# Graph convolution with residual, then a top-2 mixture-of-experts feed-forward layer

A Trainium2 kernel in raw Bass, and a series of changes to it. Each change is traced through the code, then its result is given.

The first phase normalises 16 token tiles, multiplies them by `W` and the adjacency held in `arena`, and adds the residual into `x1`. A routing loop then computes logits, top-2 experts and gates for each tile, and Pool scatters each token row into its experts' regions of the DRAM tensor `xs`, while ACT and DVE split the expert weights into fp16 high and low parts that overwrite `arena`. DVE turns the token counts into the tables `etab` and `rtab`, and padding rows follow the tokens in each expert's region. A loop over `NT` = 39 row tiles, unrolled by `U` = 4, loads rows on SP, runs `up` and `down` on PE, Gelu on ACT and the splits on DVE, and Pool adds the results into `out`. Every engine runs its own stream and is ordered by counted semaphores; several buffers, such as `g` and `hs` inside `stage[:, 0]`, alias earlier ones.

## The inputs

The reference program's inputs, by name, type and shape:

~~~text
x: float32 [2048, 256]
adj: float32 [2048, 2048]
L0_gnn_W: float32 [256, 256]
L0_gnn_b: float32 [256]
L0_ffn_gate_w: float32 [256, 8]
L0_ffn_gate_b: float32 [8]
L0_ffn_w1: float32 [8, 256, 1024]
L0_ffn_b1: float32 [8, 1024]
L0_ffn_w2: float32 [8, 1024, 256]
L0_ffn_b2: float32 [8, 256]
~~~

## The kernel

This version passes the check below.

~~~python
from contextlib import ExitStack
import concourse.bass as bass
from concourse import mybir
F32, F16, BF16 = mybir.dt.float32, mybir.dt.float16, mybir.dt.bfloat16
I32, U32 = mybir.dt.int32, mybir.dt.uint32
ACT, ALU, AX = mybir.ActivationFunctionType, mybir.AluOpType, mybir.AxisListType
P = 128
N, D, H, E, TOPK = 2048, 256, 1024, 8, 2
T = N // P
KD = D // P
HT = H // P
NT = TOPK * T + E - 1
REGION = N + P
EMPTY = E * REGION
ROW = D + E + 1
GATE0, IDCOL = D, D + E
EPS = 1e-5
XSCALE = 2.0 ** 11
EXPO_UNIT = 1 << 23
U = 4
EARLY = 4
ORDER = [0, 4, 1, 5, 2, 6, 3, 7, 8, 9, 10, 11, 12, 13, 14, 15]
BANKS = [0, 4, 0, 4, 1, 4, 1, 4, 0, 1, 4, 0, 1, 4, 0, 1]
HALF = [0, 0, 1, 0, 0, 0, 1, 0, 0, 0, 0, 0, 0, 0, 0, 0]
PREP = [0, 2, 1, 3, 4, 5, 6, 7]
XG = 4
RB = 3
LOOPS = NT // U
WCOLS = KD * H
def build(nc, t):
    ctx = ExitStack()
    with ctx:
        def sb(name, shape, dt=F32):
            return ctx.enter_context(nc.sbuf_tensor(name, shape, dt))
        def sem(name):
            return ctx.enter_context(nc.semaphore(name))
        arena = sb("arena", [P, T * N])
        Y = sb("Y", [P, T, D])
        stage = sb("stage", [P, 2, 2, WCOLS])
        b2r = sb("b2r", [P, E, D])
        gnnb = sb("gnnb", [P, D])
        W = sb("W", [P, KD, D])
        gw = sb("gw", [P, KD, E])
        gb = sb("gb", [P, E])
        b1 = sb("b1", [P, E, HT])
        xn = sb("xn", [P, 2, D])
        xnT = sb("xnT", [P, 2, D])
        nmr = sb("nmr", [P, T])
        x1 = sb("x1", [P, 2, D])
        row = sb("row", [P, RB, ROW])
        red = sb("red", [P, 2, P])
        scratch = sb("scratch", [P, WCOLS // 2])
        pad = sb("pad", [P, ROW])
        warm = sb("warm", [P, 1])
        identf = sb("identf", [P, P])
        identh = sb("identh", [P, P], F16)
        onesf = sb("onesf", [P, P])
        onesb = sb("onesb", [P, P], BF16)
        before = sb("before", [P, P], BF16)
        iota8 = sb("iota8", [P, E])
        eoff = sb("eoff", [P, E])
        tokid = sb("tokid", [P, T])
        iotat = sb("iotat", [P, NT])
        stats = sb("stats", [P, T, 6])
        mv = sb("mv", [P, T, 2])
        veps = sb("veps", [P, T])
        rstd = sb("rstd", [P, T])
        deg = sb("deg", [P, T])
        dmax = sb("dmax", [P, T])
        dpow = sb("dpow", [P, T])
        halves = sb("halves", [P, T])
        dinv = sb("dinv", [P, T])
        stats2 = sb("stats2", [P, 2, 6])
        mv2 = sb("mv2", [P, 2, 2])
        veps2 = sb("veps2", [P, 2, 1])
        rstd2 = sb("rstd2", [P, 2, 1])
        lg = sb("lg", [P, 2, E])
        top8 = sb("top8", [P, 2, E])
        idx8 = sb("idx8", [P, E], U32)
        idxf = sb("idxf", [P, 2])
        oh = sb("oh", [P, 2, TOPK, E])
        mask = sb("mask", [P, 2, E], BF16)
        cum = sb("cum", [P, T + 1, E], BF16)
        negm = sb("negm", [P, 2, 1])
        ex = sb("ex", [P, 2, E])
        sumex = sb("sumex", [P, 2, 1])
        rsum = sb("rsum", [P, 2, 1])
        base = sb("base", [P, E])
        tmp8 = sb("tmp8", [P, TOPK, E])
        slotf = sb("slotf", [P, TOPK])
        slot = sb("slot", [P, RB, TOPK], U32)
        ss = sb("ss", [P, E, 3])
        nsum = sb("nsum", [P, 3])
        ntmp = sb("ntmp", [P, 1])
        mexp = sb("mexp", [P, 3], I32)
        inv = sb("inv", [P, 3], I32)
        sc = sb("sc", [P, E, 3], I32)
        inv1 = sb("inv1", [P, E])
        inv2 = sb("inv2", [P, E])
        tl = sb("tl", [P, 6, E])
        tli = sb("tli", [P, 2, E], I32)
        etab = sb("etab", [1, NT], I32)
        rtab = sb("rtab", [1, NT], I32)
        ptab = sb("ptab", [1, E], I32)
        idu = sb("idu", [P, U, 1], U32)
        gs = sb("gs", [P, 2, 1])
        PS = ctx.enter_context(nc.psum_tensor("PS", [P, 8, 512], F32))
        halfwords = arena[:, :].bitcast(F16).rearrange("p (e w n) -> p e w n", e=E, w=2)
        w1v = halfwords[:, :, 0, :]
        w2v = halfwords[:, :, 1, :]
        def region(s):
            return PS[:, BANKS[s], HALF[s] * D:(HALF[s] + 1) * D]
        def turned(b):
            return PS[:, 2 + b, 0:D]
        def psum_Y(b):
            return PS[:, 4 + b, 0:D]
        def psum_sum(i):
            return PS[:, 6 + i % 2, 0:1]
        psum_norm, psum_rank = PS[:, 5, 0:3], PS[:, 7, 0:E]
        psum_logits, psum_count = PS[:, 6, 0:E], PS[:, 6, E:2 * E]
        def psum_h(h):
            return PS[:, h // 2, (h % 2) * P:(h % 2 + 1) * P]
        junk = scratch[:, :].bitcast(BF16)
        cmp = scratch[0:1, 0:2 * E * NT].rearrange("p (q e t) -> p q e t", q=2, e=E)
        xflat = stage[:, 0, :, :].rearrange("p q n -> p (q n)")
        x_all = xflat.rearrange("p (t d) -> p t d", d=D)
        yflat = Y[:, :, :].rearrange("p t d -> p (t d)")
        g = xflat[:, 0:2 * H].rearrange("p (b n) -> p b n", b=2)
        hs = xflat[:, 2 * H:4 * H].bitcast(F16).rearrange("p (b q n) -> p b q n", b=2, q=2)
        xrow = yflat[:, 0:U * ROW].rearrange("p (b n) -> p b n", b=U)
        y0 = U * ROW
        xT = yflat[:, y0:y0 + 2 * D].bitcast(F16).rearrange("p (b n) -> p b n", b=2)
        yout = yflat[:, y0 + 2 * D:y0 + 4 * D].rearrange("p (b n) -> p b n", b=2)
        yb = yflat[:, y0 + 4 * D:y0 + 6 * D].rearrange("p (b n) -> p b n", b=2)
        lin = W[:, 0, :]
        tt = lin[0:1, 0:6 * NT].rearrange("p (q t) -> p q t", q=6)
        xs = nc.dram_tensor("xs", (EMPTY + P, ROW), F32).ap()
        out = t["out"]
        x_in = [sem(f"x_in{g}") for g in range(XG)]
        small_in, late_in = sem("small_in"), sem("late_in")
        again_in = [sem("again_in0"), sem("again_in1")]
        adj_in = [sem(f"adj_in{i}") for i in range(T)]
        w_in = [[sem("w1_in0"), sem("w2_in0")], [sem("w1_in1"), sem("w2_in1")]]
        const_chain, consts = sem("const_chain"), sem("consts")
        dve_chain = sem("dve_chain")
        veps_ready, rstd_ready, nmr_ready = sem("veps_ready"), sem("rstd_ready"), sem("nmr_ready")
        xn_ready, xnT_psum, xnT_ready = sem("xn_ready"), sem("xnT_psum"), sem("xnT_ready")
        Y_psum, Y_ready = sem("Y_psum"), sem("Y_ready")
        red_ready, rowsum_ready = sem("red_ready"), sem("rowsum_ready")
        deg_ready, deg_pow, dinv_ready = sem("deg_ready"), sem("deg_pow"), sem("dinv_ready")
        agg_ready, lin_done, x1_ready, x1_stored = (
            sem("agg_ready"), sem("lin_done"), sem("x1_ready"), [sem("x1_stored0"), sem("x1_stored1")])
        veps2_ready, rstd2_ready = sem("veps2_ready"), sem("rstd2_ready")
        logits_psum, logits_read = sem("logits_psum"), sem("logits_read")
        cum_ready, rank_psum, rank_read = sem("cum_ready"), sem("rank_psum"), sem("rank_read")
        negm_ready, exp_ready = sem("negm_ready"), sem("exp_ready")
        row_hi, slot_ready = sem("row_hi"), sem("slot_ready")
        scattered = [sem(f"scattered{b}") for b in range(RB)]
        squares, norm_psum, norm_sum = sem("squares"), sem("norm_psum"), sem("norm_sum")
        scale_ready, hi_ready, lo_ready = sem("scale_ready"), sem("hi_ready"), sem("lo_ready")
        ptab_psum, ptab_ready = sem("ptab_psum"), sem("ptab_ready")
        count_psum, tables, pads_in = sem("count_psum"), sem("tables"), sem("pads_in")
        xrow_in = [sem(f"xrow_in{j}") for j in range(U)]
        xT_psum, xT_ready = sem("xT_psum"), sem("xT_ready")
        h_psum, g_ready, h_hi, h_split = sem("h_psum"), sem("g_ready"), sem("h_hi"), sem("h_split")
        y_psum, yb_ready, y_half, y_ready = (
            sem("y_psum"), sem("yb_ready"), sem("y_half"), sem("y_ready"))
        added = sem("added")
        pool_step = sem("pool_step")
        act_step, dve_step = sem("act_step"), sem("dve_step")
        block = ctx.enter_context(nc.Block())
        def tiles(body):
            def run(eng):
                for j in range(U):
                    body(0, j)
                with eng.Fori(1, LOOPS) as u:
                    for j in range(U):
                        body(u, j)
                for j in range(NT - U * LOOPS):
                    body(LOOPS, j)
            return run
        def later(u, j, n):
            u, j = u + (j + n) // U, (j + n) % U
            if isinstance(u, int) and U * u + j >= NT:
                return None
            return u, j
        @block.sync
        def _(sp):
            G = T // XG
            for i in range(T):
                if i < XG:
                    sp.dma_start(x_all[:, i * G:(i + 1) * G, :],
                                 t["x"][:, i * G:(i + 1) * G, :]).then_inc(x_in[i], 16)
                sp.dma_start(arena[:, i * N:(i + 1) * N], t["adjT"][i]).then_inc(adj_in[i], 16)
            sp.dma_start(b2r[:, :, :], t["b2"]).then_inc(late_in, 16)
            sp.wait_ge(consts, 1)
            sp.dma_start(xs[EMPTY:EMPTY + P, :], pad[:, :]).then_inc(pads_in, 16)
            sp.dma_start(out[N:N + P, :], pad[:, 0:D]).then_inc(pads_in, 16)
            def load_weights(n, q):
                if n == 1:
                    sp.wait_ge(xn_ready, T)
                if n >= 2:
                    sp.wait_ge(lo_ready, 2 * (n - 2) + q + 1)
                sp.dma_start(stage[:, (n + 1) % 2, q, :], t[("w1", "w2")[q]][PREP[n]])\
                  .then_inc(w_in[n % 2][q], 16)
            def load_x(s):
                sp.dma_start(x1[:, s % 2, :], t["x"][:, ORDER[s], :]).then_inc(again_in[s % 2], 16)
            load_x(0)
            load_x(1)
            for n in range(2):
                for q in range(2):
                    load_weights(n, q)
            for s in range(T):
                sp.wait_ge(x1_ready, s + 1)
                i = ORDER[s]
                sp.dma_start(out[i * P:(i + 1) * P, :], x1[:, s % 2, :])\
                  .then_inc(x1_stored[s % 2], 16)
                if s >= 1 and s + 1 < T:
                    sp.wait_ge(x1_stored[(s + 1) % 2], 16 * ((s + 1) // 2))
                    sp.wait_ge(xn_ready, T + s)
                    load_x(s + 1)
                if s >= 2 and s // 2 + 1 < E:
                    load_weights(s // 2 + 1, s % 2)
            sp.wait_ge(ptab_ready, 1)
            for e in range(E):
                r = sp.value_load(ptab[0:1, e:e + 1], min_val=0, max_val=EMPTY - 2 * P)
                sp.dma_start(xs[bass.ds(r, 2 * P), :].rearrange("(q p) w -> p q w", q=2),
                             pad[:, :].unsqueeze(1).to_broadcast([P, 2, ROW]))\
                  .then_inc(pads_in, 16)
            sp.wait_ge(tables, 1)
            sp.wait_ge(pads_in, 16 * (E + 2))
            for b in range(RB):
                sp.wait_ge(scattered[b], 16 * TOPK * len(range(b, T, RB)))
            sp.wait_ge(agg_ready, T)
            def load_rows(u, j):
                if not (isinstance(u, int) and u == 0):
                    sp.wait_ge(added, (u - 1) * U * 16 + (j + 1) * 16)
                r = sp.value_load(rtab[0:1, bass.ds(u * U + j, 1)], min_val=0, max_val=EMPTY)
                sp.dma_start(xrow[:, j, :], xs[bass.ds(r, P), :]).then_inc(xrow_in[j], 16)
            tiles(load_rows)(sp)
        @block.gpsimd
        def _(pool):
            n = [0]
            def link(ins):
                n[0] += 1
                ins.then_inc(const_chain, 1)
                pool.wait_ge(const_chain, n[0])
            pool.memset(identf[:, :], 0.0)
            pool.memset(identh[:, :], 0.0)
            pool.memset(onesf[:, :], 1.0)
            pool.memset(onesb[:, :], 1.0)
            pool.memset(before[:, :], 0.0)
            pool.memset(halves[:, :], -0.5)
            pool.memset(cum[:, 0, :], 0.0)
            link(pool.memset(pad[:, :], 0.0))
            for m in (identf, identh):
                pool.affine_select(out=m[:, :], in_=m[:, :], compare_op=ALU.not_equal, fill=1.0,
                                   base=0, pattern=[[-1, P]], channel_multiplier=1)
            pool.affine_select(out=before[:, :], in_=before[:, :], compare_op=ALU.is_ge, fill=1.0,
                               base=0, pattern=[[-1, P]], channel_multiplier=1)
            def iota(o, pattern, b, m):
                return pool.iota(o, pattern=pattern, base=b, channel_multiplier=m,
                                 allow_small_or_imprecise_dtypes=True)
            iota(iota8[:, :], [[1, E]], 0, 0)
            iota(eoff[:, :], [[REGION, E]], 0, 0)
            iota(tokid[:, :], [[P, T]], 0, 1)
            iota(iotat[:, :], [[1, NT]], 0, 0)
            iota(pad[:, IDCOL:IDCOL + 1], [[0, 1]], N, 1).then_inc(consts, 1)
            def power(o, v):
                return pool.tensor_tensor(o, v, halves[:, 0:v.shape[1]], ALU.pow)
            pool.wait_ge(consts, 1)
            G = T // XG
            for i in range(T):
                if i < XG:
                    pool.wait_ge(veps_ready, i + 1)
                    power(rstd[:, i * G:(i + 1) * G], veps[:, i * G:(i + 1) * G])\
                        .then_inc(rstd_ready, 1)
                pool.wait_ge(deg_ready, i + 1)
                power(dpow[:, i:i + 1], dmax[:, i:i + 1]).then_inc(deg_pow, 1)
            for s in range(T + 2):
                if s < T:
                    pool.wait_ge(veps2_ready, s + 1)
                    power(rstd2[:, s % 2, :], veps2[:, s % 2, :]).then_inc(rstd2_ready, 1)
                if s >= 2:
                    pool.wait_ge(slot_ready, s - 1)
                    b = (s - 2) % RB
                    if s == T + 1:
                        pool.wait_ge(pads_in, 16 * (E + 2))
                    for k in range(TOPK):
                        pool.indirect_dma_start(
                            xs[:, :], bass.IndirectOffsetOnAxis(ap=slot[:, b, k:k + 1], axis=0),
                            row[:, b, :], None).then_inc(scattered[b], 16)
            for b in range(2):
                pool.wait_ge(x1_stored[b], 16 * T // 2)
            def add_rows(u, j):
                first = isinstance(u, int) and u == 0 and j == 0
                if not first:
                    pool.wait_ge(added, (u * U + j) * 16)
                    pool.sem_inc(pool_step, 1)
                pool.wait_ge(y_ready, u * U + j + 1)
                pool.sem_inc(pool_step, 1)
                pool.indirect_dma_start(
                    out[:, :], bass.IndirectOffsetOnAxis(ap=idu[:, j, :], axis=0),
                    yout[:, j % 2, :], None, compute_op=ALU.add).then_inc(added, 16)
            tiles(add_rows)(pool)
            pool.wait_ge(added, 16 * NT)
        @block.scalar
        def _(act):
            for dst, src in ((W, "W"), (gw, "gate_w"), (b1, "b1")):
                act.dma_start(dst[:, :, :], t[src]).then_inc(small_in, 16)
            for dst, src in ((gb, "gate_b"), (gnnb, "gnn_b")):
                act.dma_start(dst[:, :], t[src]).then_inc(small_in, 16)
            def copy_xnT(n):
                act.wait_ge(xnT_psum, n + 1)
                if n >= 2:
                    if n - 2 < T:
                        act.wait_ge(Y_psum, n - 1)
                    else:
                        act.wait_ge(logits_psum, n - T - 1)
                act.activation(xnT[:, n % 2, :], turned(n % 2), ACT.Copy).then_inc(xnT_ready, 1)
            def copy_Y(i):
                act.wait_ge(Y_psum, i + 1)
                act.wait_ge(dinv_ready, i + 1)
                act.activation(Y[:, i, :], psum_Y(i % 2), ACT.Copy, scale=dinv[:, i:i + 1])\
                   .then_inc(Y_ready, 1)
            def normalise_x(i):
                act.wait_ge(nmr_ready, i // (T // XG) + 1)
                if i >= 2:
                    act.wait_ge(xnT_psum, i - 1)
                act.activation(xn[:, i % 2, :], x_all[:, i, :], ACT.Identity,
                               bias=nmr[:, i:i + 1], scale=rstd[:, i:i + 1]).then_inc(xn_ready, 1)
            normalise_x(0)
            for i in range(T + 2):
                if i + 1 < T:
                    normalise_x(i + 1)
                if i < T:
                    copy_xnT(i)
                if i >= 2:
                    copy_Y(i - 2)
            def square_sum(n, q):
                act.wait_ge(w_in[n % 2][q], 16 * (n // 2 + 1))
                if n or q:
                    act.wait_ge(squares, 3 * n + q)
                act.activation(junk, stage[:, (n + 1) % 2, q, :], ACT.Square,
                               accum_out=ss[:, n, q:q + 1]).then_inc(squares, 1)
                if q == 1:
                    act.wait_ge(squares, 3 * n + 2)
                    act.activation(junk[:, 0:HT], b1[:, PREP[n], :], ACT.Square,
                                   accum_out=ss[:, n, 2:3]).then_inc(squares, 1)
            def hi_part(n, q):
                e = PREP[n]
                w2 = w2v[:, e, :].rearrange("p (h q d) -> p h q d", q=2, d=D)
                outs = w1v[:, e, 0:WCOLS], w2[:, :, 0, :]
                src = (stage[:, (n + 1) % 2, 0, :],
                       stage[:, (n + 1) % 2, 1, :].rearrange("p (h d) -> p h d", d=D))
                act.wait_ge(scale_ready, n + 1)
                act.wait_ge(agg_ready, min(2 * n + 2 + q, T))
                act.activation(outs[q], src[q], ACT.Copy,
                               scale=sc[:, e, q:q + 1].bitcast(F32)).then_inc(hi_ready, 1)
            act.wait_ge(small_in, 16 * 5)
            for s in range(T + 1):
                if s >= 1:
                    copy_xnT(T + s - 1)
                if s < T:
                    square_sum(s // 2, s % 2)
                if s >= 1:
                    b = (s - 1) % 2
                    act.wait_ge(negm_ready, s)
                    act.activation(ex[:, b, :], lg[:, b, :], ACT.Exp, bias=negm[:, b, :],
                                   accum_out=sumex[:, b, :]).then_inc(exp_ready, 1)
                    hi_part((s - 1) // 2, (s - 1) % 2)
            act.activation(warm[:, :], onesf[:, 0:1], ACT.Gelu)
            def copy_xT(u, j):
                act.wait_ge(xT_psum, u * U + j + 1)
                act.sem_inc(act_step, 1)
                if not (isinstance(u, int) and u * U + j < 2):
                    act.wait_ge(h_psum, HT // 2 * (u * U + j - 1))
                    act.sem_inc(act_step, 1)
                act.activation(xT[:, j % 2, :], PS[:, 6 + j % 2, 0:D].bitcast(F16), ACT.Copy)\
                   .then_inc(xT_ready, 1)
            def gelus(u, j, rows=None):
                tau = u * U + j
                e = act.value_load(etab[0:1, bass.ds(tau, 1)], min_val=0, max_val=E - 1)
                for h in range(HT):
                    if h % 2 == 0:
                        act.wait_ge(h_psum, HT // 2 * tau + h // 2 + 1)
                        act.sem_inc(act_step, 1)
                    if h == 0 and not (isinstance(u, int) and tau < 2):
                        act.wait_ge(h_split, 2 * tau - 2)
                        act.sem_inc(act_step, 1)
                    act.activation(
                        g[:, j % 2, h * P:(h + 1) * P],
                        psum_h(h), ACT.Gelu,
                        bias=b1[:, bass.ds(e, 1), h:h + 1].rearrange("p a b -> p (a b)"),
                        scale=inv1[:, bass.ds(e, 1)]).then_inc(g_ready, 1)
                    if h == HT // 2 + 1 and rows:
                        copy_xT(*rows)
            act.wait_ge(tables, 1)
            copy_xT(0, 0)
            copy_xT(0, 1)
            gelus(0, 0)
            def body(u, j):
                if nxt := later(u, j, 1):
                    gelus(*nxt, rows=later(u, j, 2))
            tiles(body)(act)
        @block.vector
        def _(dve):
            n = [0]
            def link(ins):
                n[0] += 1
                ins.then_inc(dve_chain, 1)
                dve.wait_ge(dve_chain, n[0])
            G = T // XG
            def statistics(g):
                dve.wait_ge(x_in[g], 16)
                for i in range(g * G, (g + 1) * G):
                    last = dve.bn_stats(stats[:, i, :], x_all[:, i, :])
                link(last)
                for i in range(g * G, (g + 1) * G):
                    last = dve.bn_aggr(mv[:, i, :], stats[:, i, :])
                link(last)
                dve.tensor_scalar(veps[:, g * G:(g + 1) * G], mv[:, g * G:(g + 1) * G, 1], EPS,
                                  None, ALU.add).then_inc(veps_ready, 1)
            def shift(g):
                part = slice(g * G, (g + 1) * G)
                dve.wait_ge(rstd_ready, g + 1)
                dve.scalar_tensor_tensor(nmr[:, part], mv[:, part, 0], -1.0, rstd[:, part],
                                         ALU.mult, ALU.mult).then_inc(nmr_ready, 1)
            def degree(i):
                dve.wait_ge(rowsum_ready, i + 1)
                dve.tensor_copy(deg[:, i:i + 1], psum_sum(i))
                dve.tensor_scalar(dmax[:, i:i + 1], psum_sum(i), 2.0 ** -126, None,
                                  ALU.max).then_inc(deg_ready, 1)
            def inverse_root(i):
                dve.wait_ge(deg_pow, i + 1)
                dve.scalar_tensor_tensor(dinv[:, i:i + 1], deg[:, i:i + 1], 0.0,
                                         dpow[:, i:i + 1], ALU.is_gt, ALU.mult)\
                   .then_inc(dinv_ready, 1)
            statistics(0)
            shift(0)
            for i in range(T + 2):
                if i < T:
                    dve.wait_ge(adj_in[i], 16)
                    if i >= 2:
                        dve.wait_ge(rowsum_ready, i - 1)
                    dve.tensor_reduce(
                        red[:, i % 2, :],
                        arena[:, i * N:(i + 1) * N].rearrange("p (k c) -> p c k", k=T),
                        AX.X, ALU.add).then_inc(red_ready, 1)
                if i + 1 < XG:
                    statistics(i + 1)
                if 1 <= i <= T:
                    degree(i - 1)
                if 1 <= i < XG:
                    shift(i)
                if i >= 2:
                    inverse_root(i - 2)
            dve.wait_ge(small_in, 16 * 5)
            def new_x(s):
                i, b = ORDER[s], s % 2
                dve.wait_ge(agg_ready, s + 1)
                if s == 0:
                    dve.wait_ge(dinv_ready, T)
                dve.scalar_tensor_tensor(lin, region(s), dinv[:, i:i + 1], gnnb[:, :],
                                         ALU.mult, ALU.add).then_inc(lin_done, 1)
                dve.wait_ge(lin_done, s + 1)
                dve.wait_ge(again_in[b], 16 * (s // 2 + 1))
                dve.scalar_tensor_tensor(x1[:, b, :], lin, 0.0, x1[:, b, :],
                                         ALU.max, ALU.add).then_inc(x1_ready, 1)
                dve.wait_ge(x1_ready, s + 1)
                link(dve.bn_stats(stats2[:, b, :], x1[:, b, :]))
                link(dve.bn_aggr(mv2[:, b, :], stats2[:, b, :]))
                dve.tensor_scalar(veps2[:, b, :], mv2[:, b, 1:2], EPS, None, ALU.add)\
                   .then_inc(veps2_ready, 1)
            def normalise(s):
                b = s % 2
                dve.wait_ge(rstd2_ready, s + 1)
                dve.wait_ge(xnT_psum, T + s - 1)
                dve.tensor_scalar(xn[:, b, :], x1[:, b, :], mv2[:, b, 0:1], rstd2[:, b, :],
                                  ALU.subtract, ALU.mult).then_inc(xn_ready, 1)
            def split_row(s):
                b = s % 2
                dve.wait_ge(xn_ready, T + s + 1)
                if s >= RB:
                    dve.wait_ge(scattered[s % RB], 16 * TOPK * (s // RB))
                words = row[:, s % RB, 0:D].bitcast(F16)
                dve.tensor_scalar(words[:, 0:D], xn[:, b, :], XSCALE, None, ALU.mult)\
                   .then_inc(row_hi, 1)
                dve.tensor_copy(row[:, s % RB, IDCOL:IDCOL + 1], tokid[:, ORDER[s]:ORDER[s] + 1])
                dve.wait_ge(row_hi, s + 1)
                dve.scalar_tensor_tensor(words[:, D:2 * D], xn[:, b, :], XSCALE, words[:, 0:D],
                                         ALU.mult, ALU.subtract)
            def choose(s):
                b = s % 2
                dve.wait_ge(logits_psum, s + 1)
                dve.tensor_tensor(lg[:, b, :], psum_logits, gb[:, :], ALU.add)\
                   .then_inc(logits_read, 1)
                dve.wait_ge(logits_read, s + 1)
                link(dve.max(top8[:, b, :], lg[:, b, :]))
                dve.tensor_scalar(negm[:, b, :], top8[:, b, 0:1], -1.0, None, ALU.mult)\
                   .then_inc(negm_ready, 1)
                link(dve.max_index(idx8[:, :], top8[:, b, :], lg[:, b, :]))
                link(dve.tensor_copy(idxf[:, :], idx8[:, 0:TOPK]))
                for k in range(TOPK):
                    last = dve.tensor_scalar(oh[:, b, k, :], iota8[:, :], idxf[:, k:k + 1], None,
                                             ALU.is_equal)
                link(last)
                link(dve.tensor_tensor(mask[:, b, :], oh[:, b, 0, :], oh[:, b, 1, :], ALU.add))
                dve.tensor_tensor(cum[:, s + 1, :], cum[:, s, :], mask[:, b, :], ALU.add)\
                   .then_inc(cum_ready, 1)
            def gates(s):
                b = s % 2
                dve.wait_ge(exp_ready, s + 1)
                link(dve.reciprocal(rsum[:, b, :], sumex[:, b, :]))
                dve.scalar_tensor_tensor(row[:, s % RB, GATE0:GATE0 + E], ex[:, b, :],
                                         rsum[:, b, :], mask[:, b, :], ALU.mult, ALU.mult)
            def slots(s):
                b = s % 2
                dve.wait_ge(rank_psum, s + 1)
                dve.tensor_tensor(base[:, :], psum_rank, eoff[:, :], ALU.add)\
                   .then_inc(rank_read, 1)
                dve.wait_ge(rank_read, s + 1)
                for k in range(TOPK):
                    last = dve.tensor_tensor_reduce(tmp8[:, k, :], oh[:, b, k, :], base[:, :],
                                                    1.0, 0.0, ALU.mult, ALU.add, slotf[:, k:k + 1])
                link(last)
                dve.tensor_copy(slot[:, s % RB, :], slotf[:, :]).then_inc(slot_ready, 1)
            def scales(n):
                e = PREP[n]
                dve.wait_ge(norm_psum, n + 1)
                link(dve.tensor_scalar(ntmp[:, :], psum_norm[:, 2:3], 2.0, None, ALU.mult))
                dve.tensor_copy(nsum[:, 0:2], psum_norm[:, 0:2])
                dve.scalar_tensor_tensor(nsum[:, 2:3], psum_norm[:, 0:1], 2.0 * D, ntmp[:, :],
                                         ALU.mult, ALU.add).then_inc(norm_sum, 1)
                dve.wait_ge(norm_sum, n + 1)
                link(dve.tensor_scalar(mexp[:, :], nsum[:, :].bitcast(I32), 24, None,
                                       ALU.logical_shift_right))
                dve.tensor_scalar(sc[:, e, :], mexp[:, :], -float(EXPO_UNIT),
                                  204.0 * EXPO_UNIT, ALU.mult, ALU.add).then_inc(scale_ready, 1)
                link(dve.tensor_scalar(inv[:, :], mexp[:, :], float(EXPO_UNIT),
                                       50.0 * EXPO_UNIT, ALU.mult, ALU.add))
                invf = inv[:, :].bitcast(F32)
                dve.tensor_scalar(inv1[:, e:e + 1], invf[:, 0:1], 1.0 / XSCALE, None, ALU.mult)
                dve.tensor_tensor(inv2[:, e:e + 1], invf[:, 1:2], invf[:, 2:3], ALU.mult)
            def lo_part(n, q):
                e = PREP[n]
                w2 = w2v[:, e, :].rearrange("p (h q d) -> p h q d", q=2, d=D)
                outs = w1v[:, e, WCOLS:2 * WCOLS], w2[:, :, 1, :]
                his = w1v[:, e, 0:WCOLS], w2[:, :, 0, :]
                src = (stage[:, (n + 1) % 2, 0, :],
                       stage[:, (n + 1) % 2, 1, :].rearrange("p (h d) -> p h d", d=D))
                dve.wait_ge(hi_ready, 2 * n + q + 1)
                dve.scalar_tensor_tensor(outs[q], src[q], sc[:, e, q:q + 1].bitcast(F32),
                                         his[q], ALU.mult, ALU.subtract).then_inc(lo_ready, 1)
            for s in range(T):
                new_x(s)
                if s >= 2:
                    slots(s - 2)
                if s >= 1:
                    choose(s - 1)
                normalise(s)
                if s % 2:
                    scales(s // 2)
                split_row(s)
                if s >= 1:
                    gates(s - 1)
                if 1 <= s < T - 1:
                    lo_part((s - 1) // 2, (s - 1) % 2)
                if s == T - 1:
                    dve.wait_ge(ptab_psum, 1)
                    dve.tensor_tensor(ptab[0:1, :], psum_count[0:1, :], eoff[0:1, :], ALU.add)\
                       .then_inc(ptab_ready, 1)
            slots(T - 2)
            lo_part(E - 1, 0)
            choose(T - 1)
            gates(T - 1)
            slots(T - 1)
            dve.wait_ge(count_psum, 1)
            link(dve.tensor_scalar(tli[:, 0, :], psum_count, float(P - 1), None, ALU.add))
            link(dve.tensor_scalar(tli[:, 1, :], tli[:, 0, :], P.bit_length() - 1, None,
                                   ALU.logical_shift_right))
            link(dve.tensor_copy(tl[:, 0, :], tli[:, 1, :]))
            link(dve.tensor_tensor_scan(tl[:, 1, :], onesf[:, 0:E], tl[:, 0, :], 0.0,
                                        ALU.mult, ALU.add))
            def over_tiles(v):
                return v.unsqueeze(2).to_broadcast([1, E, NT])
            link(dve.tensor_tensor(cmp[:, 0, :, :],
                                   iotat[0:1, :].unsqueeze(1).to_broadcast([1, E, NT]),
                                   over_tiles(tl[0:1, 1, :]), ALU.is_ge))
            link(dve.tensor_tensor(cmp[:, 1, :, :], cmp[:, 0, :, :], over_tiles(tl[0:1, 0, :]),
                                   ALU.mult))
            for q in range(2):
                last = dve.tensor_reduce(tt[:, q, :], cmp[:, q, :, :].rearrange("p e t -> p t e"),
                                         AX.X, ALU.add)
            link(last)
            link(dve.tensor_tensor(tt[:, 2, :], iotat[0:1, :], tt[:, 1, :], ALU.subtract))
            link(dve.tensor_scalar(tt[:, 3, :], tt[:, 2, :], float(P), None, ALU.mult))
            link(dve.scalar_tensor_tensor(tt[:, 4, :], tt[:, 0, :], float(REGION), tt[:, 3, :],
                                          ALU.mult, ALU.add))
            dve.tensor_scalar(etab[:, :], tt[:, 0, :], float(E - 1), None, ALU.min)
            dve.tensor_scalar(rtab[:, :], tt[:, 4, :], float(EMPTY), None, ALU.min)\
               .then_inc(tables, 1)
            lo_part(E - 1, 1)
            dve.wait_ge(tables, 1)
            def split(u, j, halves_):
                tau = u * U + j
                e = dve.value_load(etab[0:1, bass.ds(tau, 1)], min_val=0, max_val=E - 1)
                s = sc[:, :, :].bitcast(F32)[:, bass.ds(e, 1), 2:3].rearrange("p a b -> p (a b)")
                half = H // 2
                for q in halves_:
                    cols = slice(q * half, (q + 1) * half)
                    dve.wait_ge(g_ready, HT * tau + (q + 1) * HT // 2)
                    dve.sem_inc(dve_step, 1)
                    if q == 0 and not (isinstance(u, int) and tau < 2):
                        dve.wait_ge(y_psum, tau - 1)
                        dve.sem_inc(dve_step, 1)
                    dve.tensor_scalar(hs[:, j % 2, 0, cols], g[:, j % 2, cols], s, None,
                                      ALU.mult).then_inc(h_hi, 1)
                    dve.wait_ge(h_hi, 2 * tau + q + 1)
                    dve.sem_inc(dve_step, 1)
                    dve.scalar_tensor_tensor(hs[:, j % 2, 1, cols], g[:, j % 2, cols], s,
                                             hs[:, j % 2, 0, cols], ALU.mult, ALU.subtract)\
                       .then_inc(h_split, 1)
            def result(u, j):
                tau = u * U + j
                e = dve.value_load(etab[0:1, bass.ds(tau, 1)], min_val=0, max_val=E - 1)
                gate = xrow[:, j, GATE0:GATE0 + E][:, bass.ds(e, 1)]
                dve.wait_ge(xrow_in[j], (u + 1) * 16)
                dve.sem_inc(dve_step, 1)
                if not (isinstance(u, int) and tau < 2):
                    dve.wait_ge(added, (tau - 1) * 16)
                    dve.sem_inc(dve_step, 1)
                dve.tensor_copy(idu[:, j, :], xrow[:, j, IDCOL:IDCOL + 1])
                dve.tensor_tensor(gs[:, j % 2, :], gate, inv2[:, bass.ds(e, 1)], ALU.mult)
                dve.tensor_scalar(yb[:, j % 2, :],
                                  b2r[:, bass.ds(e, 1), :].rearrange("p a b -> p (a b)"),
                                  gate, None, ALU.mult).then_inc(yb_ready, 1)
            def add_up(u, j):
                tau = u * U + j
                o, p = yout[:, j % 2, :], PS[:, 4 + j % 2, :]
                dve.wait_ge(yb_ready, tau + 1)
                dve.sem_inc(dve_step, 1)
                dve.wait_ge(y_psum, tau + 1)
                dve.sem_inc(dve_step, 1)
                dve.scalar_tensor_tensor(o, p[:, 0:D], gs[:, j % 2, :], yb[:, j % 2, :],
                                         ALU.mult, ALU.add).then_inc(y_half, 1)
                dve.wait_ge(y_half, tau + 1)
                dve.sem_inc(dve_step, 1)
                dve.scalar_tensor_tensor(o, p[:, D:2 * D], gs[:, j % 2, :], o,
                                         ALU.mult, ALU.add).then_inc(y_ready, 1)
            dve.wait_ge(late_in, 16)
            split(0, 0, (0, 1))
            def body(u, j):
                result(u, j)
                nxt = later(u, j, 1)
                if nxt:
                    split(*nxt, (0,))
                add_up(u, j)
                if nxt:
                    split(*nxt, (1,))
            tiles(body)(dve)
        @block.tensor
        def _(pe):
            def transposes(n):
                pe.wait_ge(xn_ready, n + 1)
                if n >= 2:
                    pe.wait_ge(xnT_ready, n - 1)
                for k in range(KD):
                    last = pe.transpose(turned(n % 2)[:, k * P:(k + 1) * P],
                                        xn[:, n % 2, k * P:(k + 1) * P], identf[:, :])
                last.then_inc(xnT_psum, 1)
            def product_W(i):
                pe.wait_ge(xnT_ready, i + 1)
                if i >= 2:
                    pe.wait_ge(Y_ready, i - 1)
                for k in range(KD):
                    last = pe.matmul(psum_Y(i % 2), xnT[:, i % 2, k * P:(k + 1) * P],
                                     W[:, k, :], start=(k == 0), stop=(k == KD - 1))
                last.then_inc(Y_psum, 1)
            def rowsum(i):
                pe.wait_ge(red_ready, i + 1)
                if i >= 2:
                    pe.wait_ge(deg_ready, i - 1)
                pe.matmul(psum_sum(i), red[:, i % 2, :], onesf[:, 0:1], start=True,
                          stop=True).then_inc(rowsum_ready, 1)
            half = T // 2
            def adj_product(s, ks, first=False):
                i, r = ORDER[s], region(s)
                before_it = [p for p in range(s) if BANKS[p] == BANKS[s]]
                if before_it and not first:
                    pe.wait_ge(lin_done, before_it[-1] + 1)
                for k in ks:
                    if s == 0 or first:
                        pe.wait_ge(Y_ready, k + 1)
                    c = i * N + k * P
                    last = pe.matmul(r, arena[:, c:c + P], Y[:, k, :],
                                     start=(k == 0 and not (i < EARLY and i % 2)),
                                     stop=(k == T - 1), skip_group_check=True)
                if ks[-1] == T - 1:
                    last.then_inc(agg_ready, 1)
            def logits(s):
                pe.wait_ge(xnT_ready, T + s + 1)
                if s:
                    pe.wait_ge(logits_read, s)
                if s == T - 1:
                    pe.wait_ge(ptab_ready, 1)
                for k in range(KD):
                    last = pe.matmul(psum_logits, xnT[:, s % 2, k * P:(k + 1) * P], gw[:, k, :],
                                     start=(k == 0), stop=(k == KD - 1))
                last.then_inc(logits_psum, 1)
            def ranks(s):
                pe.wait_ge(cum_ready, s + 1)
                if s:
                    pe.wait_ge(rank_read, s)
                pe.matmul(psum_rank, before[:, :], mask[:, s % 2, :], start=True, stop=False)
                pe.matmul(psum_rank, onesb[:, :], cum[:, s, :], start=False, stop=True)\
                  .then_inc(rank_psum, 1)
            def norms(n):
                pe.wait_ge(squares, 3 * n + 3)
                if n:
                    pe.wait_ge(norm_sum, n)
                pe.matmul(psum_norm, onesf[:, :], ss[:, n, :], start=True, stop=True)\
                  .then_inc(norm_psum, 1)
            pe.wait_ge(consts, 1)
            pe.wait_ge(small_in, 16 * 5)
            early = [(ORDER.index(i), range(a, a + half // 2))
                     for i in range(EARLY) for a in (0, half // 2)]
            for i in range(T + 1):
                if i < T:
                    transposes(i)
                if i:
                    product_W(i - 1)
                if i < T:
                    rowsum(i)
                if i > half:
                    adj_product(*early[i - half - 1], first=True)
            for s in range(T + 1):
                if s < T:
                    done = half if ORDER[s] < EARLY else 0
                    cuts = [done, done + (3 if not done else 1), T - 4, T]
                    adj_product(s, range(cuts[0], cuts[1]))
                if s % 2 == 0 and s >= 2:
                    norms(s // 2 - 1)
                if s < T:
                    adj_product(s, range(cuts[1], cuts[2]))
                if 1 <= s <= T:
                    transposes(T + s - 1)
                if s >= 2:
                    ranks(s - 2)
                if s == T:
                    pe.wait_ge(logits_read, T - 1)
                    pe.matmul(psum_count, onesb[:, :], cum[:, T - 1, :], start=True, stop=True)\
                      .then_inc(ptab_psum, 1)
                if s < T:
                    adj_product(s, range(cuts[2], T))
                if s >= 1:
                    logits(s - 1)
            ranks(T - 1)
            pe.wait_ge(logits_read, T)
            pe.matmul(psum_count, onesb[:, :], cum[:, T, :], start=True, stop=True)\
              .then_inc(count_psum, 1)
            pe.wait_ge(rank_read, T)
            pe.wait_ge(lo_ready, 2 * E)
            def experts(u, n):
                _, values = nc.values_load_multi_w_load_instructions(
                    etab[0:1, bass.ds(u * U, n)], engines=[mybir.EngineType.PE], min_val=0,
                    max_val=E - 1)
                return values
            def w1_at(e, q, c):
                c += q * WCOLS
                return w1v[:, bass.ds(e, 1), c:c + P].rearrange("p a b -> p (a b)")
            def w2_at(e, h):
                return w2v[:, bass.ds(e, 1), 2 * h * D:2 * (h + 1) * D]\
                    .rearrange("p a b -> p (a b)")
            def turn_rows(u, j):
                pe.wait_ge(xrow_in[j], (u + 1) * 16)
                if not (isinstance(u, int) and u * U + j < 2):
                    pe.wait_ge(xT_ready, u * U + j - 1)
                words = xrow[:, j, 0:D].bitcast(F16)
                for k in range(2 * KD):
                    last = pe.transpose(PS[:, 6 + j % 2, 0:D].bitcast(F16)[:, k * P:(k + 1) * P],
                                        words[:, k * P:(k + 1) * P], identh[:, :])
                last.then_inc(xT_psum, 1)
            def up(e, u, j, h):
                tau = u * U + j
                if h == 0:
                    pe.wait_ge(xT_ready, tau + 1)
                if h % 2 == 0 and not (isinstance(u, int) and tau == 0):
                    pe.wait_ge(g_ready, HT * (tau - 1) + h + 2)
                o = psum_h(h)
                for k in range(KD):
                    c = k * H + h * P
                    x_hi = xT[:, j % 2, k * P:(k + 1) * P]
                    x_lo = xT[:, j % 2, (KD + k) * P:(KD + k + 1) * P]
                    hi = w1_at(e, 0, c)
                    pe.matmul(o, hi, x_hi, start=(k == 0), stop=False)
                    pe.matmul(o, hi, x_lo, start=False, stop=False)
                    last = pe.matmul(o, w1_at(e, 1, c), x_hi, start=False, stop=(k == KD - 1))
                if h % 2:
                    last.then_inc(h_psum, 1)
            def down(e, u, j, h):
                tau = u * U + j
                if h == 0 and not (isinstance(u, int) and tau < 2):
                    pe.wait_ge(y_ready, tau - 1)
                if h % 4 == 0:
                    pe.wait_ge(h_split, 2 * tau + h // 4 + 1)
                o, w = PS[:, 4 + j % 2, :], w2_at(e, h)
                cols = slice(h * P, (h + 1) * P)
                pe.matmul(o, hs[:, j % 2, 0, cols], w, start=(h == 0), stop=False)
                last = pe.matmul(o[:, 0:D], hs[:, j % 2, 1, cols], w[:, 0:D], start=False,
                                 stop=(h == HT - 1))
                if h == HT - 1:
                    last.then_inc(y_psum, 1)
            pe.wait_ge(tables, 1)
            turn_rows(0, 0)
            turn_rows(0, 1)
            first = experts(0, U + 1)
            for h in range(HT):
                up(first[0], 0, 0, h)
            known = {}
            def body(u, j):
                if j == 0:
                    inside = not (isinstance(u, int) and u == LOOPS)
                    known[0] = first if isinstance(u, int) and u == 0 else \
                        experts(u, U + 1 if inside else NT - U * LOOPS)
                e = known[0]
                nxt, after = later(u, j, 1), later(u, j, 2)
                for h in range(HT):
                    if nxt:
                        up(e[j + 1], *nxt, h)
                    down(e[j], u, j, h)
                    if h == HT // 2 - 1 and after:
                        turn_rows(*after)
            tiles(body)(pe)
def kernel(**inputs):
    import numpy as np
    import concourse.bacc as bacc
    from concourse.bass_utils import run_bass_kernel_spmd
    def rows(a, p=P):
        return np.broadcast_to(np.asarray(a).reshape(1, -1), (p, np.asarray(a).size))
    i = {k: np.asarray(v) for k, v in inputs.items()}
    arrays = {
        "x": i["x"].reshape(T, P, D).transpose(1, 0, 2),
        "adjT": i["adj"].reshape(T, P, T, P).transpose(0, 3, 2, 1).reshape(T, P, N),
        "W": i["L0_gnn_W"].reshape(KD, P, D).transpose(1, 0, 2),
        "gnn_b": rows(i["L0_gnn_b"]),
        "gate_w": i["L0_ffn_gate_w"].reshape(KD, P, E).transpose(1, 0, 2),
        "gate_b": rows(i["L0_ffn_gate_b"]),
        "w1": i["L0_ffn_w1"].reshape(E, KD, P, H).transpose(0, 2, 1, 3).reshape(E, P, WCOLS),
        "b1": i["L0_ffn_b1"].reshape(E, HT, P).transpose(2, 0, 1),
        "w2": i["L0_ffn_w2"].reshape(E, HT, P, D).transpose(0, 2, 1, 3).reshape(E, P, WCOLS),
        "b2": rows(i["L0_ffn_b2"]).reshape(P, E, D),
    }
    arrays = {f"{k}_in": np.ascontiguousarray(v) for k, v in arrays.items()}
    nc = bacc.Bacc("TRN2", target_bir_lowering=False, num_devices=1)
    t = {k[:-3]: nc.dram_tensor(k, v.shape, F32, kind="ExternalInput").ap()
         for k, v in arrays.items()}
    t["out"] = nc.dram_tensor("y_out", (N + P, D), F32, kind="ExternalOutput").ap()
    build(nc, t)
    r = run_bass_kernel_spmd(nc, [arrays], core_ids=[0])
    return r.results[0]["y_out"][:N]
~~~

## The check

Each version is built for the chip and then run in the instruction-level simulator with its race detector on. The run must end, and the outputs must be finite and agree with the reference within bounds. A version can fail by a data race (a PSUM bank conflict among them), a semaphore race, a deadlock, NaN or inf, wrong values, a read of memory that it has not written, or a refusal by the build. The simulator fills memory that was never written with NaN and refuses most reads of bytes that still belong to an earlier tile.

## Change 1, to the kernel above

~~~diff
--- before.py
+++ after.py
@@ -51,7 +51,6 @@
         red = sb("red", [P, 2, P])
         scratch = sb("scratch", [P, WCOLS // 2])
         pad = sb("pad", [P, ROW])
-        warm = sb("warm", [P, 1])
         identf = sb("identf", [P, P])
         identh = sb("identh", [P, P], F16)
         onesf = sb("onesf", [P, P])
@@ -158,7 +157,6 @@
         scattered = [sem(f"scattered{b}") for b in range(RB)]
         squares, norm_psum, norm_sum = sem("squares"), sem("norm_psum"), sem("norm_sum")
         scale_ready, hi_ready, lo_ready = sem("scale_ready"), sem("hi_ready"), sem("lo_ready")
-        ptab_psum, ptab_ready = sem("ptab_psum"), sem("ptab_ready")
         count_psum, tables, pads_in = sem("count_psum"), sem("tables"), sem("pads_in")
         xrow_in = [sem(f"xrow_in{j}") for j in range(U)]
         xT_psum, xT_ready = sem("xT_psum"), sem("xT_ready")
@@ -221,13 +219,10 @@
                     load_x(s + 1)
                 if s >= 2 and s // 2 + 1 < E:
                     load_weights(s // 2 + 1, s % 2)
-            sp.wait_ge(ptab_ready, 1)
+            sp.wait_ge(tables, 1)
             for e in range(E):
-                r = sp.value_load(ptab[0:1, e:e + 1], min_val=0, max_val=EMPTY - 2 * P)
-                sp.dma_start(xs[bass.ds(r, 2 * P), :].rearrange("(q p) w -> p q w", q=2),
-                             pad[:, :].unsqueeze(1).to_broadcast([P, 2, ROW]))\
-                  .then_inc(pads_in, 16)
-            sp.wait_ge(tables, 1)
+                r = sp.value_load(ptab[0:1, e:e + 1], min_val=0, max_val=EMPTY - P)
+                sp.dma_start(xs[bass.ds(r, P), :], pad[:, :]).then_inc(pads_in, 16)
             sp.wait_ge(pads_in, 16 * (E + 2))
             for b in range(RB):
                 sp.wait_ge(scattered[b], 16 * TOPK * len(range(b, T, RB)))
@@ -284,14 +279,13 @@
                 if s >= 2:
                     pool.wait_ge(slot_ready, s - 1)
                     b = (s - 2) % RB
-                    if s == T + 1:
-                        pool.wait_ge(pads_in, 16 * (E + 2))
                     for k in range(TOPK):
                         pool.indirect_dma_start(
                             xs[:, :], bass.IndirectOffsetOnAxis(ap=slot[:, b, k:k + 1], axis=0),
                             row[:, b, :], None).then_inc(scattered[b], 16)
             for b in range(2):
                 pool.wait_ge(x1_stored[b], 16 * T // 2)
+            pool.wait_ge(pads_in, 16 * (E + 2))
             def add_rows(u, j):
                 first = isinstance(u, int) and u == 0 and j == 0
                 if not first:
@@ -369,7 +363,6 @@
                     act.activation(ex[:, b, :], lg[:, b, :], ACT.Exp, bias=negm[:, b, :],
                                    accum_out=sumex[:, b, :]).then_inc(exp_ready, 1)
                     hi_part((s - 1) // 2, (s - 1) % 2)
-            act.activation(warm[:, :], onesf[:, 0:1], ACT.Gelu)
             def copy_xT(u, j):
                 act.wait_ge(xT_psum, u * U + j + 1)
                 act.sem_inc(act_step, 1)
@@ -566,12 +559,7 @@
                     gates(s - 1)
                 if 1 <= s < T - 1:
                     lo_part((s - 1) // 2, (s - 1) % 2)
-                if s == T - 1:
-                    dve.wait_ge(ptab_psum, 1)
-                    dve.tensor_tensor(ptab[0:1, :], psum_count[0:1, :], eoff[0:1, :], ALU.add)\
-                       .then_inc(ptab_ready, 1)
             slots(T - 2)
-            lo_part(E - 1, 0)
             choose(T - 1)
             gates(T - 1)
             slots(T - 1)
@@ -600,7 +588,8 @@
             dve.tensor_scalar(etab[:, :], tt[:, 0, :], float(E - 1), None, ALU.min)
             dve.tensor_scalar(rtab[:, :], tt[:, 4, :], float(EMPTY), None, ALU.min)\
                .then_inc(tables, 1)
-            lo_part(E - 1, 1)
+            for q in range(2):
+                lo_part(E - 1, q)
             dve.wait_ge(tables, 1)
             def split(u, j, halves_):
                 tau = u * U + j
@@ -702,8 +691,6 @@
                 pe.wait_ge(xnT_ready, T + s + 1)
                 if s:
                     pe.wait_ge(logits_read, s)
-                if s == T - 1:
-                    pe.wait_ge(ptab_ready, 1)
                 for k in range(KD):
                     last = pe.matmul(psum_logits, xnT[:, s % 2, k * P:(k + 1) * P], gw[:, k, :],
                                      start=(k == 0), stop=(k == KD - 1))
@@ -747,10 +734,6 @@
                     transposes(T + s - 1)
                 if s >= 2:
                     ranks(s - 2)
-                if s == T:
-                    pe.wait_ge(logits_read, T - 1)
-                    pe.matmul(psum_count, onesb[:, :], cum[:, T - 1, :], start=True, stop=True)\
-                      .then_inc(ptab_psum, 1)
                 if s < T:
                     adj_product(s, range(cuts[2], T))
                 if s >= 1:
@@ -761,11 +744,8 @@
               .then_inc(count_psum, 1)
             pe.wait_ge(rank_read, T)
             pe.wait_ge(lo_ready, 2 * E)
-            def experts(u, n):
-                _, values = nc.values_load_multi_w_load_instructions(
-                    etab[0:1, bass.ds(u * U, n)], engines=[mybir.EngineType.PE], min_val=0,
-                    max_val=E - 1)
-                return values
+            def expert(u, j):
+                return pe.value_load(etab[0:1, bass.ds(u * U + j, 1)], min_val=0, max_val=E - 1)
             def w1_at(e, q, c):
                 c += q * WCOLS
                 return w1v[:, bass.ds(e, 1), c:c + P].rearrange("p a b -> p (a b)")
@@ -814,21 +794,21 @@
             pe.wait_ge(tables, 1)
             turn_rows(0, 0)
             turn_rows(0, 1)
-            first = experts(0, U + 1)
+            e0 = expert(0, 0)
             for h in range(HT):
-                up(first[0], 0, 0, h)
-            known = {}
+                up(e0, 0, 0, h)
+            known = [None, e0]
             def body(u, j):
                 if j == 0:
-                    inside = not (isinstance(u, int) and u == LOOPS)
-                    known[0] = first if isinstance(u, int) and u == 0 else \
-                        experts(u, U + 1 if inside else NT - U * LOOPS)
-                e = known[0]
+                    known[1] = expert(u, j)
+                known[0] = known[1]
                 nxt, after = later(u, j, 1), later(u, j, 2)
+                if nxt:
+                    known[1] = expert(*nxt)
                 for h in range(HT):
                     if nxt:
-                        up(e[j + 1], *nxt, h)
-                    down(e[j], u, j, h)
+                        up(known[1], *nxt, h)
+                    down(known[0], u, j, h)
                     if h == HT // 2 - 1 and after:
                         turn_rows(*after)
             tiles(body)(pe)
~~~

The change moves the pad writes into `xs` after `tables` with P rows per expert, removes the early count and its semaphores, moves both last `lo_part` calls together, and loads PE's expert indices per tile. Two things are to be checked: whether `known[0]` and `known[1]` name the experts of the tiles that `down` and `up` process, and whether every `ptab` entry is written before SP's `value_load` reads it.

`body` loads `known[1] = expert(u, j)` when `j == 0`, copies `known[1]` to `known[0]`, and loads `expert(*nxt)` into `known[1]` when `nxt` exists. So `down(known[0], u, j, h)` uses entry `u * U + j` and `up(known[1], *nxt, h)` the entry after it. The reload at `j == 0` stands inside the `Fori` body, so each trip reads its own entry. With `NT` 39 and `LOOPS` 9 the tail is tiles 36 to 38, and `later(9, 2, 1)` returns `None`. This place holds.

SP now passes `sp.wait_ge(tables, 1)` and loads `ptab[0:1, e:e + 1]` for eight values of `e`. In the kernel above, one instruction writes `ptab`: `dve.tensor_tensor(ptab[0:1, :], psum_count[0:1, :], eoff[0:1, :], ALU.add)` under `if s == T - 1:`. The diff deletes it with the early count. The count that remains, after `count_psum`, goes into `tli`, `tl`, `etab` and `rtab`.

`tables` is raised by the `rtab` instruction, so it releases SP while all eight `ptab` entries are unwritten. The load for `e` = 0 already reads memory that holds no value.

Verdict: it reads memory that it has not written, or goes out of bounds.

Result: the version read memory that it had not written, or went out of bounds.

~~~text
RuntimeError: Attempt to read data for sbuf tensor ptab (id: 72) accessed memory that's uninitialized
~~~

## Change 2, to the kernel above

~~~diff
--- before.py
+++ after.py
@@ -51,7 +51,6 @@
         red = sb("red", [P, 2, P])
         scratch = sb("scratch", [P, WCOLS // 2])
         pad = sb("pad", [P, ROW])
-        warm = sb("warm", [P, 1])
         identf = sb("identf", [P, P])
         identh = sb("identh", [P, P], F16)
         onesf = sb("onesf", [P, P])
@@ -158,7 +157,6 @@
         scattered = [sem(f"scattered{b}") for b in range(RB)]
         squares, norm_psum, norm_sum = sem("squares"), sem("norm_psum"), sem("norm_sum")
         scale_ready, hi_ready, lo_ready = sem("scale_ready"), sem("hi_ready"), sem("lo_ready")
-        ptab_psum, ptab_ready = sem("ptab_psum"), sem("ptab_ready")
         count_psum, tables, pads_in = sem("count_psum"), sem("tables"), sem("pads_in")
         xrow_in = [sem(f"xrow_in{j}") for j in range(U)]
         xT_psum, xT_ready = sem("xT_psum"), sem("xT_ready")
@@ -221,13 +219,10 @@
                     load_x(s + 1)
                 if s >= 2 and s // 2 + 1 < E:
                     load_weights(s // 2 + 1, s % 2)
-            sp.wait_ge(ptab_ready, 1)
+            sp.wait_ge(tables, 1)
             for e in range(E):
-                r = sp.value_load(ptab[0:1, e:e + 1], min_val=0, max_val=EMPTY - 2 * P)
-                sp.dma_start(xs[bass.ds(r, 2 * P), :].rearrange("(q p) w -> p q w", q=2),
-                             pad[:, :].unsqueeze(1).to_broadcast([P, 2, ROW]))\
-                  .then_inc(pads_in, 16)
-            sp.wait_ge(tables, 1)
+                r = sp.value_load(ptab[0:1, e:e + 1], min_val=0, max_val=EMPTY - P)
+                sp.dma_start(xs[bass.ds(r, P), :], pad[:, :]).then_inc(pads_in, 16)
             sp.wait_ge(pads_in, 16 * (E + 2))
             for b in range(RB):
                 sp.wait_ge(scattered[b], 16 * TOPK * len(range(b, T, RB)))
@@ -284,14 +279,13 @@
                 if s >= 2:
                     pool.wait_ge(slot_ready, s - 1)
                     b = (s - 2) % RB
-                    if s == T + 1:
-                        pool.wait_ge(pads_in, 16 * (E + 2))
                     for k in range(TOPK):
                         pool.indirect_dma_start(
                             xs[:, :], bass.IndirectOffsetOnAxis(ap=slot[:, b, k:k + 1], axis=0),
                             row[:, b, :], None).then_inc(scattered[b], 16)
             for b in range(2):
                 pool.wait_ge(x1_stored[b], 16 * T // 2)
+            pool.wait_ge(pads_in, 16 * (E + 2))
             def add_rows(u, j):
                 first = isinstance(u, int) and u == 0 and j == 0
                 if not first:
@@ -369,7 +363,6 @@
                     act.activation(ex[:, b, :], lg[:, b, :], ACT.Exp, bias=negm[:, b, :],
                                    accum_out=sumex[:, b, :]).then_inc(exp_ready, 1)
                     hi_part((s - 1) // 2, (s - 1) % 2)
-            act.activation(warm[:, :], onesf[:, 0:1], ACT.Gelu)
             def copy_xT(u, j):
                 act.wait_ge(xT_psum, u * U + j + 1)
                 act.sem_inc(act_step, 1)
@@ -566,29 +559,24 @@
                     gates(s - 1)
                 if 1 <= s < T - 1:
                     lo_part((s - 1) // 2, (s - 1) % 2)
-                if s == T - 1:
-                    dve.wait_ge(ptab_psum, 1)
-                    dve.tensor_tensor(ptab[0:1, :], psum_count[0:1, :], eoff[0:1, :], ALU.add)\
-                       .then_inc(ptab_ready, 1)
             slots(T - 2)
-            lo_part(E - 1, 0)
             choose(T - 1)
             gates(T - 1)
             slots(T - 1)
             dve.wait_ge(count_psum, 1)
-            link(dve.tensor_scalar(tli[:, 0, :], psum_count, float(P - 1), None, ALU.add))
+            dve.tensor_scalar(tli[:, 0, :], psum_count, float(P - 1), None, ALU.add)
+            link(dve.tensor_tensor(ptab[0:1, :], psum_count[0:1, :], eoff[0:1, :], ALU.add))
             link(dve.tensor_scalar(tli[:, 1, :], tli[:, 0, :], P.bit_length() - 1, None,
                                    ALU.logical_shift_right))
             link(dve.tensor_copy(tl[:, 0, :], tli[:, 1, :]))
             link(dve.tensor_tensor_scan(tl[:, 1, :], onesf[:, 0:E], tl[:, 0, :], 0.0,
                                         ALU.mult, ALU.add))
-            def over_tiles(v):
-                return v.unsqueeze(2).to_broadcast([1, E, NT])
-            link(dve.tensor_tensor(cmp[:, 0, :, :],
-                                   iotat[0:1, :].unsqueeze(1).to_broadcast([1, E, NT]),
-                                   over_tiles(tl[0:1, 1, :]), ALU.is_ge))
-            link(dve.tensor_tensor(cmp[:, 1, :, :], cmp[:, 0, :, :], over_tiles(tl[0:1, 0, :]),
-                                   ALU.mult))
+            for e in range(E):
+                dve.tensor_scalar(cmp[:, 0, e, :], iotat[0:1, :], tl[0:1, 1, e:e + 1], None,
+                                  ALU.is_ge)
+                last = dve.tensor_scalar(cmp[:, 1, e, :], iotat[0:1, :], tl[0:1, 1, e:e + 1],
+                                         tl[0:1, 0, e:e + 1], ALU.is_ge, ALU.mult)
+            link(last)
             for q in range(2):
                 last = dve.tensor_reduce(tt[:, q, :], cmp[:, q, :, :].rearrange("p e t -> p t e"),
                                          AX.X, ALU.add)
@@ -600,7 +588,8 @@
             dve.tensor_scalar(etab[:, :], tt[:, 0, :], float(E - 1), None, ALU.min)
             dve.tensor_scalar(rtab[:, :], tt[:, 4, :], float(EMPTY), None, ALU.min)\
                .then_inc(tables, 1)
-            lo_part(E - 1, 1)
+            for q in range(2):
+                lo_part(E - 1, q)
             dve.wait_ge(tables, 1)
             def split(u, j, halves_):
                 tau = u * U + j
@@ -702,8 +691,6 @@
                 pe.wait_ge(xnT_ready, T + s + 1)
                 if s:
                     pe.wait_ge(logits_read, s)
-                if s == T - 1:
-                    pe.wait_ge(ptab_ready, 1)
                 for k in range(KD):
                     last = pe.matmul(psum_logits, xnT[:, s % 2, k * P:(k + 1) * P], gw[:, k, :],
                                      start=(k == 0), stop=(k == KD - 1))
@@ -747,10 +734,6 @@
                     transposes(T + s - 1)
                 if s >= 2:
                     ranks(s - 2)
-                if s == T:
-                    pe.wait_ge(logits_read, T - 1)
-                    pe.matmul(psum_count, onesb[:, :], cum[:, T - 1, :], start=True, stop=True)\
-                      .then_inc(ptab_psum, 1)
                 if s < T:
                     adj_product(s, range(cuts[2], T))
                 if s >= 1:
~~~

The change computes `ptab` from the final count, writes P pad rows per expert after `tables`, builds `cmp` with per-expert `tensor_scalar` instructions, and groups the last `lo_part` calls. Two things are to be checked: whether `ptab` is complete when `tables` releases SP and its pad rows stay clear of the scattered rows in `xs`, and whether both halves of `cmp` hold the intended values before `tensor_reduce` reads them.

`link(dve.tensor_tensor(ptab[0:1, :], psum_count[0:1, :], eoff[0:1, :], ALU.add))` runs after `count_psum`, and `link` waits for it. The `rtab` instruction that raises `tables` comes later, so SP finds all eight entries. Entry `e` is `e * REGION` plus the expert's full count c. `ranks` numbers that expert's tokens 0 to c - 1, while the pad rows are c to c + 127. With c at most 2048 they end at 2175, inside `REGION` = 2176, and the largest start equals `EMPTY - P`. The rows are disjoint, so the scatters need no wait on the pads. SP still awaits `pads_in` at 160, ten DMAs of 16, and every `scattered` total before `load_rows`.

For each `e`, one `tensor_scalar` writes the comparison into `cmp[:, 0, e, :]`, and the next writes it times `tl[0:1, 0, e:e + 1]` into `cmp[:, 1, e, :]`. Both `tl` rows were linked beforehand. VectorE's queue is strict FIFO, so `link(last)` on the sixteenth instruction stands behind the other fifteen and before `tensor_reduce`.

`lo_ready` receives 14 + 2 = 16 increments, and `lo_part(E - 1, 1)` is the last.

Verdict: it passes the check.

Result: the version passed the check.

## Change 3, to the kernel above

~~~diff
--- before.py
+++ after.py
@@ -284,8 +284,6 @@
                 if s >= 2:
                     pool.wait_ge(slot_ready, s - 1)
                     b = (s - 2) % RB
-                    if s == T + 1:
-                        pool.wait_ge(pads_in, 16 * (E + 2))
                     for k in range(TOPK):
                         pool.indirect_dma_start(
                             xs[:, :], bass.IndirectOffsetOnAxis(ap=slot[:, b, k:k + 1], axis=0),
@@ -600,7 +598,8 @@
             dve.tensor_scalar(etab[:, :], tt[:, 0, :], float(E - 1), None, ALU.min)
             dve.tensor_scalar(rtab[:, :], tt[:, 4, :], float(EMPTY), None, ALU.min)\
                .then_inc(tables, 1)
-            lo_part(E - 1, 1)
+            for q in range(2):
+                lo_part(E - 1, q)
             dve.wait_ge(tables, 1)
             def split(u, j, halves_):
                 tau = u * U + j
~~~

The change removes Pool's wait on `pads_in` before the last tile's scatters and replaces `lo_part(E - 1, 1)` after `tables` with a loop over both values of `q`. Two things are to be checked: whether the last scatters into `xs` are ordered after any pad write to the same rows, and whether `lo_ready` at `2 * E` means that every low part is written.

`ptab` is computed from `cum[:, T - 1, :]`, the count over the first fifteen tiles, and SP writes `2 * P` = 256 pad rows per expert from there. `slots(T - 1)` starts the last tile's ranks at that same count, so its first token for expert `e` gets row `ptab[e]`. One tile gives an expert at most 128 rows, so all its scattered rows lie among pad rows.

Without the removed line, Pool issues these scatters at `s` = 17 after `pool.wait_ge(slot_ready, s - 1)`, a count that DVE raises without regard to `pads_in`. Pads travel on SP's queue and scatters on Pool's. The Trainium skill (DMA: Bandwidth & Descriptors) gives only the awaited completion semaphore as an order between DMAs. Two writes to the same `xs` rows are unordered, and a pad that lands last erases a token.

At the second place `lo_ready` gets 14 + 1 + 2 = 17 increments, so 16 arrives before `lo_part(E - 1, 1)`. That fault shows later: the first `up` needs rows that `load_rows` fetches only after SP's waits on `scattered`.

Verdict: it fails with a data race.

Result: the version failed with a data race.

~~~text
RaceCondition: Single-core race (core 0)
WRITE(xs) without proper synchronization with prior op WRITE(xs) that updates pads_in to 112, but this WRITE only waited on pads_in >= 32. Both are SDMA packets (numbered per (queue, engine) ring, over the whole run, in the order their producers registered them): prior is packets on HWDGE queue of SP (qSPDynamicHW) engines 0,1,2,3,4,5,6,7,8,9,10,11,12,13,14,15 (#75 on engine 0); current is packet #30 on SWDGE queue 0 (qPoolDynamic) engine 0: different DMA queues, and nothing but a waited semaphore orders packets across queues. Remedy: wait the earlier DMA's semaphore before issuing the later o [cut]
[cut]
~~~

## Change 4, on top of change 2

~~~diff
--- before.py
+++ after.py
@@ -744,11 +744,8 @@
               .then_inc(count_psum, 1)
             pe.wait_ge(rank_read, T)
             pe.wait_ge(lo_ready, 2 * E)
-            def experts(u, n):
-                _, values = nc.values_load_multi_w_load_instructions(
-                    etab[0:1, bass.ds(u * U, n)], engines=[mybir.EngineType.PE], min_val=0,
-                    max_val=E - 1)
-                return values
+            def expert(u, j):
+                return pe.value_load(etab[0:1, bass.ds(u * U + j, 1)], min_val=0, max_val=E - 1)
             def w1_at(e, q, c):
                 c += q * WCOLS
                 return w1v[:, bass.ds(e, 1), c:c + P].rearrange("p a b -> p (a b)")
@@ -797,21 +794,21 @@
             pe.wait_ge(tables, 1)
             turn_rows(0, 0)
             turn_rows(0, 1)
-            first = experts(0, U + 1)
+            e0 = expert(0, 0)
             for h in range(HT):
-                up(first[0], 0, 0, h)
-            known = {}
+                up(e0, 0, 0, h)
+            known = [None, e0]
             def body(u, j):
                 if j == 0:
-                    inside = not (isinstance(u, int) and u == LOOPS)
-                    known[0] = first if isinstance(u, int) and u == 0 else \
-                        experts(u, U + 1 if inside else NT - U * LOOPS)
-                e = known[0]
+                    known[1] = expert(u, j)
+                known[0] = known[1]
                 nxt, after = later(u, j, 1), later(u, j, 2)
+                if nxt:
+                    known[1] = expert(*nxt)
                 for h in range(HT):
                     if nxt:
-                        up(e[j + 1], *nxt, h)
-                    down(e[j], u, j, h)
+                        up(known[1], *nxt, h)
+                    down(known[0], u, j, h)
                     if h == HT // 2 - 1 and after:
                         turn_rows(*after)
             tiles(body)(pe)
~~~

The change replaces PE's batched `experts` load with `expert`, a `value_load` of one `etab` entry per tile, and carries the current and next values in `known`. Two things are to be checked: whether `known[0]` and `known[1]` match the tiles of `down` and `up` across the edges of the `Fori` loop, and whether each index that `expert` receives from `later` stays inside `etab`.

In `body(0, 0)` the line `known[1] = expert(u, j)` loads entry 0 and `known[0]` takes it; `expert(*nxt)` then puts entry 1 in `known[1]`. At `j` = 1 to 3 `known[0]` takes over the entry loaded one tile before, so `down` has entry `u * U + j` and `up` the next one. At `j` = 3 the next entry is `(u + 1) * U`. A value loaded there is not carried over an edge of the loop: each `Fori` trip and the tail start at `j == 0`, where `expert(u, j)` is loaded again by an instruction inside that body.

`NT` is 2 * 16 + 7 = 39 and `LOOPS` is 9, so four tiles precede the loop, `u` runs from 1 to 8, and the tail is tiles 36, 37 and 38. Inside the loop the largest index is 36, at `u` = 8 and `j` = 3. In the tail the loads reach 37 and 38. `later(9, 2, 1)` meets 39 >= 39 and returns `None`, so `expert` and `up` are skipped.

Every index lies within the 39 entries of `etab`, and `pe.wait_ge(tables, 1)` precedes the first load.

Verdict: it passes the check.

Result: the version passed the check.
